# A change to a kernel

A Trainium2 kernel in Tile. Each change is traced through the code before it is run; then its result is given, and at the end why.

## The inputs

From the reference program:

~~~python
kernel_name = 'mk_seq_preln_d1_jaxref_r4_7d0c1f'
~~~

The reference program's inputs, by name, type and shape:

~~~text
L0_attn_dense: float32 [4, 1024, 256]
L0_attn_adj_rows: int32 [32768]
L0_attn_adj_cols: int32 [32768]
L0_attn_adj_vals: float32 [32768]
L0_attn_wq: float32 [256, 64]
L0_attn_wk: float32 [256, 64]
L0_attn_wv_w: float32 [256, 256]
L0_attn_wv_b: float32 [256]
L0_attn_qkv_w: float32 [256, 1536]
L0_attn_out_w: float32 [512, 256]
L0_attn_out_b: float32 [256]
L0_attn_conv_w: float32 [8, 1, 33, 1]
L0_ffn_Wr: float32 [8, 256]
L0_ffn_W1: float32 [8, 1024, 256]
L0_ffn_W2: float32 [8, 256, 1024]
L0_ffn_W3: float32 [8, 1024, 256]
~~~

## The kernel

This version passes the check below. Parts that the changes do not touch are left out, as marked.

~~~python
from contextlib import ExitStack, nullcontext
import concourse.bass as bass
import concourse.tile as tile
from concourse import bass_isa, mybir
from concourse.masks import make_identity
from concourse._compat import with_exitstack
F32 = mybir.dt.float32
BF16 = mybir.dt.bfloat16
I32 = mybir.dt.int32
AF = mybir.ActivationFunctionType
ALU = mybir.AluOpType
AX = mybir.AxisListType
PSUM = bass.MemoryType.PSUM
DRAM = bass.MemoryType.DRAM
P = 128
B, N, D = 4, 1024, 256
NT = N // P
KD = D // P
H, DH, M = 8, 64, 64
NP = H // 2
# ... lines 21 to 23 left out
E = 32768
EC = E // P
CC = 88
EG = 8
DQ = 64
PL = 2
REST = 8
KB = 22
NX, FF = 8, 1024
NF = FF // P
NR = NX - 1
REG = B * N
NS = B * N // P + NR
# ... lines 37 to 42 left out
def tile_kernel(
# ... lines 44 to 52 left out
    wv_b: bass.AP,
    qkv_w: bass.AP,
    out_w: bass.AP,
    out_b: bass.AP,
    conv_rev: bass.AP,
    wr_t: bass.AP,
    w1_t: bass.AP,
    w2_t: bass.AP,
    w3_t: bass.AP,
    out: bass.AP,
):
    nc = tc.nc
    mm = nc.tensor.matmul
    def pool(name, bufs=1, **kw):
        return tc.tile_pool(name=name, bufs=bufs, **kw)
    const = ctx.enter_context(pool("const"))
    main = ctx.enter_context(pool("main", 8))
# ... lines 70 to 80 stand in the diff
    nc.gpsimd.memset(eps, EPS)
    ones = const.tile([P, P], F32, name="ones")
    nc.gpsimd.memset(ones, 1.0)
    iota_i = const.tile([P, P], I32, name="iota_i")
    nc.gpsimd.iota(iota_i, pattern=[[1, P]], base=0, channel_multiplier=0)
    iota = const.tile([P, P], F32, name="iota")
    nc.vector.tensor_copy(iota, iota_i)
    desc = const.tile([P, NX - 1], F32, name="desc")
    nc.vector.tensor_scalar(desc, iota[:, : NX - 1], -1.0, float(NX - 1), ALU.mult, ALU.add)
    identb = const.tile([P, P], BF16, name="identb")
    nc.vector.tensor_copy(identb, ident)
    def norm_stats(xt, t, what):
        mv = main.tile([P, B, 2], F32, tag="mv", name=f"mv{what}{t}", bufs=2)
        for b in range(B):
            st = main.tile([P, 6], F32, tag="st", name=f"st{what}{t}_{b}", bufs=4)
            nc.vector.bn_stats(st, xt[:, b, :])
            nc.vector.bn_aggr(mv[:, b, :], st)
        rstd = main.tile([P, B], F32, tag="rstd" + what, name=f"rstd{what}{t}")
        nmr = main.tile([P, B], F32, tag="nmr" + what, name=f"nmr{what}{t}")
        std = main.tile([P, B], F32, tag="std", name=f"std{what}{t}", bufs=2)
        nc.scalar.activation(std, mv[:, :, 1], AF.Sqrt, bias=eps)
        nc.vector.reciprocal(rstd, std)
        nc.vector.scalar_tensor_tensor(nmr, mv[:, :, 0], -1.0, rstd, ALU.mult, ALU.mult)
        return rstd, nmr
    def evac(i, dst, src, scale=None):
        if i % 2:
            if scale is None:
                nc.scalar.copy(dst, src)
            else:
                nc.scalar.activation(dst, src, AF.Copy, scale=scale)
        elif scale is None:
# ... lines 112 to 118 stand in the diff
    conv_d = dram.tile([H, P * (CW + 1)], F32, name="conv_d")
    edges_end = ctx.enter_context(ExitStack())
    ed = edges_end.enter_context(pool("edges"))
    row_lo = ed.tile([P, EC], BF16, name="row_lo")
# ... lines 123 to 128 stand in the diff
    qkT = ed.tile([P, N], F32, name="qkT")
    keys = [ed.tile([P, EC], F32, name=f"key{i}") for i in range(3)]
    packed = [ed.tile([P, CC], F32, name=f"packed{i}") for i in range(3)]
    cell = ed.tile([P, CC], I32, name="cell")
    pval = ed.tile([P, CC], F32, name="pval")
    most = ed.tile([P, 1], F32, name="most")
    over = ed.tile([P, 1], I32, name="over")
    one_lo = ed.tile([P, CC // 4, 32, 4], BF16, name="one_lo")
    one_hi = ed.tile([P, 32, CC], BF16, name="one_hi")
    def split3(dst, src, tmp):
        for i in range(3):
            nc.vector.tensor_copy(dst(i), src)
# ... lines 141 to 147 stand in the diff
        nc.vector.tensor_scalar(place, rows_i, P - 1, None, ALU.bitwise_and)
        nc.vector.tensor_copy(row_lo, place)
        nc.vector.tensor_scalar(place, rows_i, 7, None, ALU.arith_shift_right)
        nc.vector.tensor_copy(row_hi, place)
        nc.vector.tensor_scalar(rf, rows_i, 0.0, float(N - 1), ALU.max, ALU.min)
        nc.vector.tensor_tensor(rin, rf, rows_i, ALU.is_equal)
        cf, neg = wide("cf"), wide("neg")
        nc.vector.tensor_scalar(neg, vals, 0.0, None, ALU.not_equal)
        nc.vector.tensor_tensor(rin, rin, neg, ALU.mult)
        nc.vector.tensor_scalar(neg, cols_i, 0.0, float(N), ALU.is_lt, ALU.mult)
        nc.vector.tensor_tensor(cf, cols_i, neg, ALU.add)
        nc.vector.tensor_scalar(cf, cf, 0.0, float(N - 1), ALU.max, ALU.min)
        nc.vector.tensor_scalar(neg, cf, float(N - 1), None, ALU.is_equal)
        nc.vector.tensor_tensor(neg, neg, rin, ALU.mult)
        nc.vector.tensor_tensor(rin, rin, neg, ALU.subtract)
        n = et.tile([P, 1], F32, name="n")
# ... lines 164 to 171 stand in the diff
        for i, key in enumerate(keys):
            if i:
                bits = vals.bitcast(I32)
                if i == 1:
                    nc.vector.tensor_scalar(
                        what, bits, 16, 0xFFFF, ALU.arith_shift_right, ALU.bitwise_and
                    )
                else:
                    nc.vector.tensor_scalar(what, bits, 0xFFFF, None, ALU.bitwise_and)
            nc.vector.tensor_tensor(what, what, place, ALU.bitwise_or)
            nc.vector.tensor_tensor(key.bitcast(I32), what, mask, ALU.bitwise_and)
        nc.vector.tensor_tensor(neg, neg, vals, ALU.mult)
        split3(lambda i: last3[:, i], neg, neg)
# ... lines 185 to 188 left out
    def value(val, picked, b):
        _, b1, b2 = (s.bitcast(I32) for s in picked)
# ... lines 191 to 216 left out
    def edge_hots(et):
        lo, hi = et.tile([P, CC], BF16, name="lo5"), et.tile([P, CC], BF16, name="hi5")
        b = et.tile([P, CC], I32, name="hb")
        none = et.tile([P, CC], F32, name="hnone")
        b0 = packed[0].bitcast(I32)
        nc.vector.tensor_scalar(none, packed[0], 0.0, float(N * N), ALU.is_equal, ALU.mult)
        nc.vector.tensor_scalar(b, b0, 31, None, ALU.bitwise_and)
        nc.vector.tensor_tensor(lo, b, none, ALU.add)
        nc.vector.tensor_scalar(b, b0, 5, 31, ALU.logical_shift_right, ALU.bitwise_and)
        nc.vector.tensor_copy(hi, b)
        shape = [P, CC // 4, 32, 4]
        nc.vector.tensor_tensor(
            one_lo, lo.rearrange("p (g e) -> p g e", e=4).unsqueeze(2).to_broadcast(shape),
            iota_x[:, 0:32, 0:4].unsqueeze(1).to_broadcast(shape), ALU.is_equal,
        )
        shape = [P, 32, CC // 8, 8]
        nc.vector.tensor_tensor(
            one_hi.rearrange("p r (g e) -> p r g e", e=8),
            hi.rearrange("p (g e) -> p g e", e=8).unsqueeze(1).to_broadcast(shape),
            iota_x[:, 0:32, 0:8].unsqueeze(2).to_broadcast(shape), ALU.is_equal,
        )
    def edge_last(et, ps, gs):
        for g in gs:
            cs = slice(g * 16, g * 16 + 16)
            oh = et.tile([P, P, 16], BF16, tag="ohl", name=f"ohl{g}")
            nc.vector.tensor_tensor(
                oh, row_lo[:, cs].unsqueeze(1).to_broadcast([P, P, 16]), iota_x, ALU.is_equal
            )
            hi = et.tile([P, NT, 16], BF16, tag="hil", name=f"hil{g}")
            nc.vector.tensor_tensor(
                hi, row_hi[:, cs].unsqueeze(1).to_broadcast([P, NT, 16]), iota_x[:, 0:NT, :],
                ALU.is_equal,
            )
            rt = et.tile([P, 3, NT, 16], BF16, tag="rtl", name=f"rtl{g}")
            shape = [P, 3, NT, 16]
            nc.vector.tensor_tensor(
                rt, last3[:, :, cs].unsqueeze(2).to_broadcast(shape),
                hi.unsqueeze(1).to_broadcast(shape), ALU.mult,
            )
            pb = ps.tile([P, 512], F32, tag="ps", name=f"pl3_{g}")
            for i in range(16):
                mm(pb[:, 0 : 3 * NT], lhsT=oh[:, :, i],
                   rhs=rt[:, :, :, i].rearrange("p k h -> p (k h)"), start=(i == 0), stop=(i == 15))
            pbv = pb[:, 0 : 3 * NT].rearrange("p (k h) -> p h k", h=NT)
            if g:
                add = et.tile([P, NT], F32, tag="ladd", name=f"ladd{g}", bufs=2)
                nc.vector.tensor_reduce(add, pbv, AX.X, ALU.add)
                nc.vector.tensor_tensor(lastv, lastv, add, ALU.add)
            else:
                nc.vector.tensor_reduce(lastv, pbv, AX.X, ALU.add)
    iota_x = ed.tile([P, P, 16], BF16, name="iota_x")
    nc.vector.tensor_copy(iota_x, iota.unsqueeze(2).to_broadcast([P, P, 16]))
    with ExitStack() as at:
        wp = at.enter_context(pool("aw"))
# ... lines 271 to 307 stand in the diff
                nc.sync.dma_start(
# ... lines 309 to 324 stand in the diff
        nc.gpsimd.memset(near, 1.0)
        L = N // M
        nc.gpsimd.affine_select(
            out=near, in_=near, pattern=[[P, 4], [-L, 32]], compare_op=ALU.is_ge, fill=0.0,
            base=0, channel_multiplier=1,
        )
        nc.gpsimd.affine_select(
            out=near, in_=near, pattern=[[-P, 4], [L, 32]], compare_op=ALU.is_ge, fill=0.0,
            base=L - 1, channel_multiplier=-1,
        )
        jbd = ap.tile([P, P], F32, name="jbd", bufs=1)
        nc.gpsimd.memset(jbd, 0.0)
        nc.gpsimd.memset(jbd[0:64, 0:64], 1.0)
        nc.gpsimd.memset(jbd[64:128, 64:128], 1.0)
        qbd = ap.tile([P, NP, B, P], F32, name="qbd", bufs=1)
        kbd = ap.tile([P, NP, P], F32, name="kbd", bufs=1)
        xbd = wp.tile([P, NP, P], F32, name="xbd")
# ... lines 342 to 372 stand in the diff
        pT = ap.tile([P, KD, B, M], F32, name="pT", bufs=1)
        pt = ps.tile([P, KD, B, M], F32, tag="ps", name="ptl")
        for b in range(B):
            if b % 2:
                nc.scalar.activation(pl_x[:, b], pool_x[0:M, b], AF.Identity, bias=mean_l[:, b : b + 1])
            else:
                nc.vector.tensor_scalar(pl_x[:, b], pool_x[0:M, b], mean_l[:, b : b + 1], None, ALU.add)
# ... lines 380 to 386 stand in the diff
            for g in gs:
# ... lines 388 to 404 stand in the diff
            for i in range(2):
                f0 = i * H * DH + c * P
                for k in range(KD):
                    mm(pl[:, i, :], lhsT=wqk8[:, k, f0 : f0 + P],
                       rhs=pT[:, k].rearrange("p b m -> p (b m)"),
                       start=(k == 0), stop=(k == KD - 1))
            plv = pl.rearrange("p i (b m) -> p i b m", b=B)
            for j in range(2):
                r = slice(64 * j, 64 * j + 64)
                nc.vector.tensor_scalar_mul(qbd[r, c, :, r], plv[r, 0], DH ** -0.5 / L)
                nc.scalar.activation(kbd[r, c, r], plv[r, 1, 0], AF.Copy, scale=1.0 / L)
            nc.scalar.activation(klt[:, c], plv[:, 1], AF.Copy, scale=1.0 / L)
        a2 = ap.tile([P, B * NP, M], F32, name="a2", bufs=1)
        rsum = wp.tile([P, B * NP], F32, name="rsum")
        for h2 in range(2):
            pa2 = ps.tile([P, 8, M], F32, tag="ps", name=f"pa2_{h2}")
# ... lines 421 to 423 left out
            mx = ap.tile([P, 8], F32, tag="mx", name=f"mx2_{h2}")
            nc.vector.tensor_reduce(mx, pa2, AX.X, ALU.max)
            av = a2[:, h2 * 8 : h2 * 8 + 8, :]
            nc.vector.tensor_tensor(av, pa2, mx.unsqueeze(2).to_broadcast([P, 8, M]), ALU.subtract)
            nc.scalar.activation(av, av, AF.Exp)
            sm = ap.tile([P, 8], F32, tag="sm", name=f"sm2_{h2}")
# ... lines 430 to 437 left out
        for h2 in range(2):
# ... lines 439 to 449 left out
        g1 = hw.tile([P, KD, H * M], F32, name="g1")
        g3 = hw.tile([P, KD, H * M], F32, name="g3")
        for k in range(KD):
            for dst, wt, l, scale in ((g3, wT[1], qbd[:, :, 0, :], None), (g1, wT[0], kbd, DH ** -0.5)):
                pg = ps.tile([P, NP, P], F32, tag="ps", name="pg_lm")
# ... lines 455 to 460 left out
            pt = ps.tile([P, NP, P], F32, tag="ps", name=f"pto{k}")
# ... lines 462 to 465 left out
        pw = ps.tile([P, NP, P], F32, tag="ps", name="pwox")
# ... lines 467 to 471 left out
        pw = ps.tile([P, NP, P], F32, tag="ps", name="pbqk")
# ... lines 473 to 483 left out
        def prod(name, lhsT, rhs):
            pz = psz.tile([P, NP, P], F32, tag="pz", name=name)
# ... lines 486 to 491 left out
        pxt = psz.tile([P, NP, P], F32, tag="pz", name="pxt")
# ... lines 493 to 497 left out
        nc.scalar.activation(zT, xbd, AF.Copy, scale=isc)
        stt = nc.vector.scalar_tensor_tensor
        for it in range(PINV):
            psq = prod(f"psq{it}", za, za)
            zu = zt("zu", f"zu{it}")
            stt(zu, za, 7.0, psq, ALU.mult, ALU.subtract)
            if it < PINV - 1:
                sq = zt("sq", f"sq{it}")
                nc.scalar.activation(sq, psq, AF.Copy, scale=0.25)
                zy = zt("zy", f"zy{it}")
                stt(zy, za, 13.0 / 15.0, psq, ALU.mult, ALU.subtract)
                pza = prod(f"pza{it}", sq, zu)
                zn = zt("za", f"za_{it + 1}")
                stt(zn, zy, 3.75, pza, ALU.mult, ALU.add)
            zw = zt("zw", f"zw{it}")
            stt(zw, za, -15.0, id13.unsqueeze(1).to_broadcast([P, NP, P]), ALU.mult, ALU.add)
            nc.vector.tensor_tensor(zw, zw, prod(f"pzu{it}", za, zu), ALU.add)
# ... lines 515 to 520 stand in the diff
            for k in range(KD):
# ... lines 522 to 531 stand in the diff
                cs = slice(n2 * 512, n2 * 512 + 512)
                for k in range(KD):
                    mm(p3[:, cs], lhsT=g3[:, k, c * P : (c + 1) * P], rhs=d0T[:, k, cs],
                       start=(k == 0), stop=(k == KD - 1))
            mx3 = hp.tile([P, 1], F32, tag="mx3", name=f"mx3_{c}")
            nc.vector.tensor_reduce(mx3, p3, AX.X, ALU.max, negate=True)
            e3 = hp.tile([P, N], F32, tag="e3", name=f"e3_{c}", bufs=1)
# ... lines 539 to 551 stand in the diff
                   start=(s == 0), stop=(s == NT - 1))
# ... lines 553 to 580 stand in the diff
        zb = xbd
        nc.vector.tensor_copy(zb, pzb)
        inv.close()
        ep = at.enter_context(pool("edges2", 2))
        for n2 in range(2):
            lo, hi = n2 * 512, n2 * 512 + 512
            for c in range(NP):
                po = ps.tile([P, 512], F32, tag="ps", name=f"po{c}_{n2}")
                mm(po, lhsT=zb[:, c, :], rhs=a1T[:, c, lo:hi], start=True, stop=False)
                for j in range(2):
                    h = 2 * c + j
                    reach = []
                    for s in range(NT):
                        o0 = s * P - CK // 2
                        a, b = max(o0, lo), min(o0 + CW, hi)
                        if a < b:
                            reach.append((s, a, b, a - o0))
# ... lines 598 to 602 left out
        for n2 in range(2):
            cs = slice(n2 * 512, n2 * 512 + 512)
            pq = ps.tile([P, 512], F32, tag="ps", name=f"pqk{n2}")
            for k in range(KD):
                mm(pq, lhsT=wqk[:, k, :], rhs=d0T[:, k, cs], start=(k == 0), stop=False)
            for c in range(NP):
                mm(pq, lhsT=wox[:, c, :], rhs=a1T[:, c, cs], start=False, stop=(c == NP - 1))
            nc.scalar.activation(qkT[:, cs], pq, AF.Identity, bias=bqk)
        for n2 in range(2):
            ts = slice(n2 * 4, n2 * 4 + 4)
            pt = ps.tile([P, 4, P], F32, tag="ps", name=f"ptq{n2}")
            for i in range(4):
                s = n2 * 4 + i
                nc.tensor.transpose(pt[:, i, :], qkT[:, s * P : (s + 1) * P], ident)
            nc.scalar.copy(kn[:, ts], pt[:, :, DQ:])
            nc.vector.tensor_scalar_mul(qn[:, ts], pt[:, :, 0:DQ], 0.125)
        nc.sync.dma_start(out=k_d.rearrange("(t p) d -> p t d", p=P), in_=kn)
        pce = ps.tile([P, 512], F32, tag="ps", name="pce")
# ... lines 621 to 632 stand in the diff
        for h in range(4):
            mm(pn[:, 0:NT], lhsT=spread[:, h, :], rhs=edges[:, :, h], start=(h == 0), stop=False)
        onesb = wp.tile([P, 1], BF16, name="onesb")
        nc.vector.memset(onesb, 1.0)
        av = []
        for c in range(NT):
            av.append(late.tile([P, N], F32, tag="T", name=f"av{c}"))
            for i in range(PL):
                ac = ep.tile([P, N], F32, tag="ac", name=f"ac{c}_{i}") if i else av[c]
                nc.sync.dma_start(out=ac, in_=a_v[i][:, c])
                nz = ep.tile([P, NT, P], BF16, tag="nz", name=f"nz{c}_{i}")
                nc.vector.tensor_scalar(
                    nz.rearrange("p t r -> p (t r)"), ac, 0.0, None, ALU.not_equal
                )
                if i:
                    nc.vector.tensor_tensor(nz, nz, before, ALU.add)
                before = nz
                if i:
                    nc.vector.tensor_tensor(av[c], av[c], ac, ALU.add)
            for t in range(NT):
                mm(pn[:, t : t + 1], lhsT=nz[:, t, :], rhs=onesb,
                   start=False, stop=(c == NT - 1 and t == NT - 1))
# ... lines 655 to 677 stand in the diff
            col4.unsqueeze(2).to_broadcast([P, 4, 32]), ALU.mult,
        )
        lo_t = ep.tile([P, CC // 4, P], BF16, name="lo_t", bufs=1)
        for g in range(0, CC // 4, 8):
            n = min(8, CC // 4 - g)
            pt = ps.tile([P, 8, P], BF16, tag="ps", name=f"plo{g}")
            for i in range(n):
                nc.tensor.transpose(
                    pt[:, i, :], one_lo[:, g + i].rearrange("p l c -> p (l c)"), identb
                )
            nc.scalar.copy(lo_t[:, g : g + n, :], pt[:, 0:n, :])
        hit = ep.tile([P, CC], F32, name="hit", bufs=1)
        for g in range(0, CC, 16):
            n = min(16, CC - g)
            pk = ps.tile([P, 16, 32], F32, tag="ps", name=f"pk{g}")
# ... lines 693 to 696 left out
            hx = ep.tile([P, 16, 32], F32, tag="hx", name=f"hx{g}")
# ... lines 698 to 701 left out
            nc.vector.tensor_reduce(hit[:, g : g + n], hx[:, 0:n, :], AX.X, ALU.add)
        nbad = wp.tile([P, 1], F32, name="nbad")
        nc.vector.tensor_reduce(nbad, hit, AX.X, ALU.add)
        worst = wp.tile([P, 1], F32, name="worst")
        nc.gpsimd.partition_all_reduce(worst, nbad, P, bass_isa.ReduceOp.max)
        nc.vector.tensor_scalar(worst, worst, float(EG), 0.0, ALU.subtract, ALU.max)
        nc.vector.scalar_tensor_tensor(over, most, float(CC), worst, ALU.subtract, ALU.max)
        taken = ep.tile([P, CC], I32, name="taken", bufs=1)
        nc.vector.tensor_scalar(taken, hit, -1.0, None, ALU.mult)
# ... lines 711 to 716 stand in the diff
                mm(px, lhsT=a1T[:, c, t * P : (t + 1) * P], rhs=wo[:, c, :],
                   start=(c == 0), stop=(c == NP - 1))
            nc.vector.tensor_tensor(xg[:, t, :], px, outb, ALU.add)
    rc_ = ctx.enter_context(pool("r", side="right"))
    wpool = ctx.enter_context(pool("w", 2, side="right"))
    ph = ctx.enter_context(pool("ph", 4, space=PSUM))
    po_ = ctx.enter_context(pool("po", 2, space=PSUM))
    pm = ctx.enter_context(pool("pm", 2, space=PSUM))
    latest = [None]
# ... lines 726 to 746 left out
    nc.gpsimd.affine_select(
        out=low, in_=low, pattern=[[1, P]], compare_op=ALU.is_gt, fill=0.0,
        base=0, channel_multiplier=-1,
# ... lines 750 to 760 left out
            pt = pm.tile([P, B, P], F32, tag="pm", name=f"ptv{name}_{k}")
# ... lines 762 to 778 left out
    with ExitStack() as tl:
        sp = tl.enter_context(pool("s", 2))
        tok_i = sp.tile([P, NT * B], I32, name="tok_i", bufs=1)
        nc.gpsimd.iota(tok_i, pattern=[[P, NT], [N, B]], base=0, channel_multiplier=1)
        nc.vector.tensor_copy(tok, tok_i)
        own_i = sp.tile([P, 1], I32, name="own_i", bufs=1)
        nc.gpsimd.iota(own_i, pattern=[[1, 1]], base=0, channel_multiplier=1)
# ... lines 786 to 789 left out
        for rows in meta_d.rearrange("(q p c) w -> q p c w", q=8, p=P):
# ... lines 791 to 796 left out
        def direct(keys, name, acc, first, last):
            def some(what, dt=F32):
                return sp.tile([P, EG], dt, tag="d" + what, name=f"d{what}{name}")
# ... lines 800 to 816 left out
            shape = [P, EG, P]
            nc.vector.tensor_tensor(
                oh, lo.unsqueeze(2).to_broadcast(shape), iota.unsqueeze(1).to_broadcast(shape),
                ALU.is_equal,
            )
            hv = sp.tile([P, EG, NT], F32, tag="hv", name=f"hv{name}")
            shape = [P, EG, NT]
            nc.vector.tensor_tensor(
                hv, hi.unsqueeze(2).to_broadcast(shape),
                iota[:, 0:NT].unsqueeze(1).to_broadcast(shape), ALU.is_equal,
            )
            nc.vector.tensor_tensor(hv, hv, dv.unsqueeze(2).to_broadcast(shape), ALU.mult)
            for i in range(EG):
                kv = sp.tile([P, NT, DQ], F32, tag="kv", name=f"kv{name}_{i}")
                shape = [P, NT, DQ]
                nc.vector.tensor_tensor(
                    kv, hv[:, i, :].unsqueeze(2).to_broadcast(shape),
                    kg[:, i, :].unsqueeze(1).to_broadcast(shape), ALU.mult,
# ... lines 835 to 860 stand in the diff
        dot(term, pg)
        nc.vector.tensor_tensor(ar, ar, term, ALU.add)
        for t in range(2):
            rstd, nmr = stats[t]
            ln = sp.tile([P, B, D], F32, tag="ln", name=f"ln{t}", bufs=1)
            for b in range(B):
                nc.scalar.activation(
                    ln[:, b, :], x[t][:, b, :], AF.Identity, bias=nmr[:, b : b + 1],
                    scale=rstd[:, b : b + 1],
                )
            values(t, turned(sp, ln, f"e{t}"), ph, "ph")
        beyond = nc.values_load(over[0:1, 0:1], min_val=0, max_val=EC)
        with tc.If(beyond > 0):
            pg = ph.tile([P, NT, DQ], F32, tag="ph", name="pg_more")
            more = [packed] * (CC // EG - 1) + [keys] * ((EC - CC) // EG)
# ... lines 876 to 885 left out
        nc.scalar.activation(alpha, ar, AF.Exp, bias=amx, accum_out=asum)
        pt = pm.tile([P, 512], F32, tag="pm", name="ptot")
# ... lines 888 to 897 left out
    def place(t, sel, gate):
        seen = tp.tile([P, B + 1, NR], F32, tag="seen", name=f"seen{t}", bufs=2)
        pt = pm.tile([P, 512], F32, tag="pm", name=f"ppl{t}")
# ... lines 901 to 904 left out
        before = pt[:, 0:w].rearrange("p (b e) -> p b e", b=B)
# ... lines 906 to 930 left out
    def prologue(t):
        rstd, nmr = stats[t]
        xt = x[t]
# ... lines 934 to 965 left out
            pt = pm.tile([P, B, P], F32, tag="pm", name=f"pty{t}_{k}")
# ... lines 967 to 969 left out
        plg = pm.tile([P, 512], F32, tag="pm", name=f"plg{t}")[:, 0 : B * NX].rearrange(
            "p (b e) -> p b e", b=B
        )
# ... lines 973 to 980 left out
        mx, sm = small("gmx", 1), small("gsm", 1)
# ... lines 982 to 1002 left out
    def slots():
# ... lines 1004 to 1031 left out
        shape = [P, NS, NR]
# ... lines 1033 to 1042 left out
        pt = pm.tile([P, 512], F32, tag="pm", name="pmg")
# ... lines 1044 to 1050 left out
    def up(t, hs, fs):
        w1, w3, _ = w_all
        rhs = yT[t].rearrange("p k b n -> p k (b n)")
        for f in fs:
            pa = ph.tile([P, 512], F32, tag="ph", name=f"pa{t}_{f}")
            pb = ph.tile([P, 512], F32, tag="ph", name=f"pb{t}_{f}")
# ... lines 1057 to 1087 left out
        pt = pm.tile([P, KD, P], F32, tag="pm", name=f"pys{s}")
# ... lines 1089 to 1093 left out
    def slot_up(s, w, yst, half):
        w1, w3 = w
        fs = slice(half * 512, half * 512 + 512)
        pa = ph.tile([P, 512], F32, tag="ph", name=f"sa{s}_{half}")
        pb = ph.tile([P, 512], F32, tag="ph", name=f"sb{s}_{half}")
        for dst, wt in ((pa, w1), (pb, w3)):
# ... lines 1100 to 1107 left out
        pt = pm.tile([P, 512], F32, tag="pm", name=f"pht{s}_{half}")
# ... lines 1109 to 1129 left out
    for t in range(NT):
# ... lines 1131 to 1137 left out
        else:
            tab, ids, gate, full = slots()
            rows = {s: slot_rows(s, "ys", y_d) for s in range(3)}
# ... lines 1141 to 1193 left out
def kernel(**inputs):
# ... lines 1195 to 1219 left out
    for name, v in given.items():
        v = np.ascontiguousarray(v)
        arrays[f"in_{name}"] = v
        args.append(nc.dram_tensor(f"in_{name}", v.shape, mybir.dt.from_np(v.dtype), kind="ExternalInput").ap())
    args.append(nc.dram_tensor("out_0", (B, N, D), F32, kind="ExternalOutput").ap())
# ... lines 1225 to 1228 left out
~~~

## The check

Each version is built for the chip and then run in the instruction-level simulator with its race detector on. The run must end, and the outputs must be finite and agree with the reference within bounds. A version can fail by a data race, a semaphore race, a deadlock, NaN or inf, wrong values, a read of memory that it has not written, or a refusal by the build. The simulator fills memory that was never written with NaN and refuses most reads of bytes that still belong to an earlier tile. Tile gives a tile its slot at its first write; tiles of one tag take their slots in the order in which the code first writes them, while other ready work may be reordered; a deadlock over slots is found when the kernel is built. The race detector takes semaphore waits and drains, with what follows from them, as order. Queue order serves between TensorE's matmuls and transposes, except in the row-tile case below; on another engine it does not order a compute instruction's write after an earlier compute instruction's read, whatever the distance. It also counts as data races, when nothing orders them, two engines on one PSUM bank and 32-partition quadrant, reads included; two matmuls from different row tiles of one tiling mode into one bank and quadrant; and two Pool instructions in which different Q7 cores both read or both write the same 16 partitions, the cores being counted from each operand's start partition. A wait on an engine's compute instruction covers its earlier compute instructions. Most reads of SBUF or PSUM bytes last written under another tensor's name are refused, padding included.

## Change 1, to the kernel above

~~~diff
--- before.py
+++ after.py
@@ -70,11 +70,15 @@
     dram = ctx.enter_context(pool("dram", space=DRAM))
     dense_v = dense.rearrange("b (t p) d -> p t b d", p=P)
     out_v = out.rearrange("b (t p) d -> p t b d", p=P)
-    x = []
-    for t in range(NT):
-        xt = main.tile([P, B, D], F32, tag="x", name=f"x{t}")
-        nc.sync.dma_start(out=xt, in_=dense_v[:, t])
-        x.append(xt)
+    xa = const.tile([P, NT, B, D], F32, name="xa")
+    for b in range(B):
+        nc.sync.dma_start(out=xa[:, :, b, :], in_=dense_v[:, :, b, :])
+    x = [xa[:, t] for t in range(NT)]
+    heads, fresh = ExitStack(), ExitStack()
+    hw = heads.enter_context(pool("headsw", side="right"))
+    eb = fresh.enter_context(pool("edgesin", side="right"))
+    zero = eb.tile([P, N // 2], F32, name="zero")
+    nc.gpsimd.memset(zero, 0.0)
     ident = const.tile([P, P], F32, name="ident")
     make_identity(nc, ident)
     eps = const.tile([P, 1], F32, name="eps")
@@ -112,7 +116,7 @@
             nc.vector.tensor_copy(dst, src)
         else:
             nc.vector.tensor_scalar_mul(dst, src, scale)
-    stats, scattered = [], []
+    scattered = []
     xg = const.tile([P, NT, D], F32, name="xg")
     a_d = [dram.tile([N * N, 1], F32, name=f"a_d{i}") for i in range(PL)]
     k_d = dram.tile([N, DQ], F32, name="k_d")
@@ -123,6 +127,7 @@
     row_hi = ed.tile([P, EC], BF16, name="row_hi")
     last3 = ed.tile([P, 3, EC], BF16, name="last3")
     lastv = ed.tile([P, NT], F32, name="lastv")
+    ar = ed.tile([P, NT], F32, name="ar")
     good = ed.tile([P, NT], F32, name="good")
     qn = ed.tile([P, NT, DQ], F32, name="qn")
     kn = ed.tile([P, NT, DQ], F32, name="kn")
@@ -141,7 +146,7 @@
             if i < 2:
                 nc.vector.tensor_tensor(tmp, src, dst(i), ALU.subtract)
                 src = tmp
-    def edge_keys(et, rows_i, cols_i, vals):
+    def edge_keys(et, rows_i, cols_i, vals, slot):
         def wide(name, dt=F32):
             return et.tile([P, EC], dt, name=name, bufs=1)
         place, rf, rin = wide("place", I32), wide("rf"), wide("rin")
@@ -164,8 +169,7 @@
         nc.vector.tensor_reduce(n, rin, AX.X, ALU.add)
         nc.gpsimd.partition_all_reduce(most, n, P, bass_isa.ReduceOp.max)
         mask = cols_i
-        nc.gpsimd.iota(place, pattern=[[-1, EC]], base=EC - 1 + 64, channel_multiplier=0)
-        nc.vector.tensor_scalar(place, place, KB, None, ALU.logical_shift_left)
+        nc.vector.tensor_scalar(place, slot, KB, None, ALU.logical_shift_left)
         nc.vector.tensor_scalar(mask, rin, -1.0, None, ALU.mult)
         what = rows_i
         nc.vector.scalar_tensor_tensor(what, cf, float(N), rf, ALU.mult, ALU.add)
@@ -271,37 +275,18 @@
         ps = at.enter_context(pool("aps", 4, space=PSUM))
         psz = at.enter_context(pool("apz", 2, space=PSUM))
         psw = at.enter_context(pool("apw", 1, space=PSUM))
-        pre, heads, fresh = ExitStack(), ExitStack(), ExitStack()
+        pre = ExitStack()
         ap = pre.enter_context(pool("pre", 2))
-        hw = heads.enter_context(pool("headsw", side="right"))
-        eb = fresh.enter_context(pool("edgesin", side="right"))
         rows_i = eb.tile([P, EC], I32, name="rows_i")
         cols_i = eb.tile([P, EC], I32, name="cols_i")
         vals = eb.tile([P, EC], F32, name="vals")
         for dst, src in ((rows_i, adj_rows), (cols_i, adj_cols), (vals, adj_vals)):
             nc.scalar.dma_start(out=dst, in_=src.rearrange("(p c) -> p c", c=EC))
+        slot = eb.tile([P, EC], I32, name="slot")
+        nc.gpsimd.iota(slot, pattern=[[-1, EC]], base=EC - 1 + 64, channel_multiplier=0)
         qkv_v = qkv_w.rearrange("(k p) f -> p k f", p=P)
         wqk8 = ap.tile([P, KD, 2 * H * DH], F32, name="wqk8", bufs=1)
         nc.scalar.dma_start(out=wqk8, in_=qkv_v[:, :, 0 : 2 * H * DH])
-        wv8 = hw.tile([P, KD, H * DH], F32, name="wv8")
-        nc.scalar.dma_start(out=wv8, in_=qkv_v[:, :, 2 * H * DH :])
-        wo = wp.tile([P, NP, D], F32, name="wo")
-        nc.scalar.dma_start(out=wo, in_=out_w.rearrange("(c p) d -> p c d", p=P))
-        wqk = wp.tile([P, KD, P], F32, name="wqk")
-        nc.scalar.dma_start(out=wqk[:, :, 0:DQ], in_=wq.rearrange("(k p) d -> p k d", p=P))
-        nc.scalar.dma_start(out=wqk[:, :, DQ:], in_=wk.rearrange("(k p) d -> p k d", p=P))
-        outb = const.tile([P, D], F32, name="outb")
-        nc.scalar.dma_start(out=outb, in_=out_b.partition_broadcast(P))
-        outbT = wp.tile([P, KD], F32, name="outbT")
-        nc.scalar.dma_start(out=outbT, in_=out_b.rearrange("(k p) -> p k", p=P))
-        wv_sb = const.tile([P, KD, D], F32, name="wv_sb")
-        nc.scalar.dma_start(out=wv_sb, in_=wv_w.rearrange("(k p) d -> p k d", p=P))
-        wvb = const.tile([P, D], F32, name="wvb")
-        nc.scalar.dma_start(out=wvb, in_=wv_b.partition_broadcast(P))
-        wr_sb = const.tile([P, KD, NX], F32, name="wr_sb")
-        nc.scalar.dma_start(out=wr_sb, in_=wr_t.rearrange("(k p) e -> p k e", p=P))
-        zero = ap.tile([P, N // 2], F32, name="zero", bufs=1)
-        nc.gpsimd.memset(zero, 0.0)
         a_v = [a.rearrange("(c p r) o -> p c (r o)", p=P, r=N) for a in a_d]
         for a in a_v:
             for half in range(2):
@@ -309,16 +294,33 @@
                     out=a[:, :, half * 512 : half * 512 + 512],
                     in_=zero.unsqueeze(1).to_broadcast([P, NT, 512]),
                 )
-        nc.gpsimd.dma_start(
+        wv8 = hw.tile([P, KD, H * DH], F32, name="wv8")
+        nc.sync.dma_start(out=wv8, in_=qkv_v[:, :, 2 * H * DH :])
+        wo = wp.tile([P, NP, D], F32, name="wo")
+        nc.sync.dma_start(out=wo, in_=out_w.rearrange("(c p) d -> p c d", p=P))
+        wqk = wp.tile([P, KD, P], F32, name="wqk")
+        nc.sync.dma_start(out=wqk[:, :, 0:DQ], in_=wq.rearrange("(k p) d -> p k d", p=P))
+        nc.sync.dma_start(out=wqk[:, :, DQ:], in_=wk.rearrange("(k p) d -> p k d", p=P))
+        outb = const.tile([P, D], F32, name="outb")
+        nc.sync.dma_start(out=outb, in_=out_b.partition_broadcast(P))
+        outbT = wp.tile([P, KD], F32, name="outbT")
+        nc.sync.dma_start(out=outbT, in_=out_b.rearrange("(k p) -> p k", p=P))
+        wv_sb = const.tile([P, KD, D], F32, name="wv_sb")
+        nc.sync.dma_start(out=wv_sb, in_=wv_w.rearrange("(k p) d -> p k d", p=P))
+        wvb = const.tile([P, D], F32, name="wvb")
+        nc.sync.dma_start(out=wvb, in_=wv_b.partition_broadcast(P))
+        wr_sb = const.tile([P, KD, NX], F32, name="wr_sb")
+        nc.sync.dma_start(out=wr_sb, in_=wr_t.rearrange("(k p) e -> p k e", p=P))
+        nc.sync.dma_start(
             out=conv_d.rearrange("h (p x) -> p h x", x=CW + 1),
             in_=zero[:, 0 : CW + 1].unsqueeze(1).to_broadcast([P, H, CW + 1]),
         )
-        nc.gpsimd.dma_start(
+        nc.sync.dma_start(
             out=conv_d.rearrange("h (p x) -> p h x", x=CW + 1)[:, :, 0:CK],
             in_=conv_rev.unsqueeze(0).to_broadcast([P, H, CK]),
         )
         band = wp.tile([P, H, CW], F32, name="band")
-        nc.gpsimd.dma_start(
+        nc.sync.dma_start(
             out=band, in_=conv_d[:, 0 : P * CW].rearrange("h (p j) -> p h j", j=CW)
         )
         near = ap.tile([P, 4, 32], F32, name="near", bufs=1)
@@ -342,31 +344,61 @@
         bbd = wp.tile([P, NP, P], F32, name="bbd")
         for z in (qbd, kbd, xbd, bbd):
             nc.gpsimd.memset(z, 0.0)
+        wT = []
+        for i in range(2):
+            wt = ap.tile([P, NP, D], F32, name=f"wT{i}", bufs=1)
+            wT.append(wt)
+            for h2 in range(2):
+                pt = ps.tile([P, 2, D], F32, tag="ps", name=f"ptw{i}_{h2}")
+                for j in range(2):
+                    f0 = i * H * DH + (2 * h2 + j) * P
+                    for k in range(KD):
+                        nc.tensor.transpose(pt[:, j, k * P : (k + 1) * P], wqk8[:, k, f0 : f0 + P], ident)
+                nc.scalar.copy(wt[:, 2 * h2 : 2 * h2 + 2], pt)
+        lane_i = wp.tile([P, 1], I32, name="lane_i")
+        nc.gpsimd.iota(lane_i, pattern=[[1, 1]], base=0, channel_multiplier=1)
         d0T = wp.tile([P, KD, N], F32, name="d0T")
         pool_x = psw.tile([P, B, D], F32, tag="wide", name="pool_x")
         pool_m = psz.tile([P, NP, P], F32, tag="pz", name="pool_m")[:, 0, 0:B]
+        mva = ap.tile([P, B, NT, 2], F32, name="mva", bufs=1)
+        rstda = const.tile([P, NT, B], F32, name="rstda")
+        nmra = const.tile([P, NT, B], F32, name="nmra")
+        stats = [(rstda[:, t], nmra[:, t]) for t in range(NT)]
+        for b in range(B):
+            for t in range(NT):
+                st = main.tile([P, 6], F32, tag="st", name=f"sta{b}_{t}", bufs=4)
+                nc.vector.bn_stats(st, x[t][:, b, :])
+                nc.vector.bn_aggr(mva[:, b, t, :], st)
+            rstd, nmr = rstda[:, :, b], nmra[:, :, b]
+            std = main.tile([P, NT], F32, tag="stda", name=f"stda{b}", bufs=2)
+            nc.scalar.activation(std, mva[:, b, :, 1], AF.Sqrt, bias=eps)
+            nc.vector.reciprocal(rstd, std)
+            nc.vector.scalar_tensor_tensor(nmr, mva[:, b, :, 0], -1.0, rstd, ALU.mult, ALU.mult)
+            gw = ap.tile([P, 2, 4, 32], F32, tag="gw", name=f"gw{b}")
+            shape = [P, 2, 4, 32]
+            nc.gpsimd.tensor_tensor(
+                gw, near.unsqueeze(1).to_broadcast(shape),
+                rstd.rearrange("p (a i) -> p a i", i=4).unsqueeze(3).to_broadcast(shape), ALU.mult,
+            )
+            for t in range(NT):
+                a, i = divmod(t, 4)
+                mm(pool_x[32 * a : 32 * a + 32, b, :], lhsT=gw[:, a, i], rhs=x[t][:, b, :],
+                   start=(i == 0 and b % 2 == 0), stop=(i == 3 and b % 2 == 1))
+            for t in range(NT) if b == 0 else ():
+                d0 = ap.tile([P, D], F32, tag="d0", name=f"d0_{t}")
+                nc.scalar.activation(
+                    d0, x[t][:, 0, :], AF.Identity, bias=nmr[:, t : t + 1], scale=rstd[:, t : t + 1]
+                )
+                pt = ps.tile([P, 512], F32, tag="ps", name=f"ptr{t}")[:, 0 : KD * P].rearrange(
+                    "p (k n) -> p k n", k=KD
+                )
+                for k in range(KD):
+                    nc.tensor.transpose(pt[:, k, :], d0[:, k * P : (k + 1) * P], ident)
+                nc.scalar.copy(d0T[:, :, t * P : (t + 1) * P], pt)
         for t in range(NT):
-            rstd, nmr = norm_stats(x[t], t, "a")
-            stats.append((rstd, nmr))
-            i, rows = t % 4, slice(32 * (t // 4), 32 * (t // 4) + 32)
-            gw = ap.tile([P, B, 32], F32, tag="gw", name=f"gw{t}")
-            shape = [P, B, 32]
-            nc.vector.tensor_tensor(
-                gw, near[:, i].unsqueeze(1).to_broadcast(shape),
-                rstd.unsqueeze(2).to_broadcast(shape), ALU.mult,
-            )
-            for b in range(B):
-                mm(pool_x[rows, b, :], lhsT=gw[:, b, :], rhs=x[t][:, b, :],
-                   start=(i == 0 and b % 2 == 0), stop=(i == 3 and b % 2 == 1))
-            mm(pool_m[rows], lhsT=near[:, i], rhs=nmr, start=(i == 0), stop=(i == 3))
-            d0 = ap.tile([P, D], F32, tag="d0", name=f"d0_{t}")
-            nc.scalar.activation(d0, x[t][:, 0, :], AF.Identity, bias=nmr[:, 0:1], scale=rstd[:, 0:1])
-            pt = ps.tile([P, 512], F32, tag="ps", name=f"ptr{t}")[:, 0 : KD * P].rearrange(
-                "p (k n) -> p k n", k=KD
-            )
-            for k in range(KD):
-                nc.tensor.transpose(pt[:, k, :], d0[:, k * P : (k + 1) * P], ident)
-            nc.scalar.copy(d0T[:, :, t * P : (t + 1) * P], pt)
+            a, i = divmod(t, 4)
+            mm(pool_m[32 * a : 32 * a + 32], lhsT=near[:, i], rhs=nmra[:, t, :],
+               start=(i == 0), stop=(i == 3))
         mean_l = ap.tile([M, B], F32, name="mean_l", bufs=1)
         nc.vector.tensor_copy(mean_l, pool_m[0:M])
         pl_x = ap.tile([M, B, D], F32, name="pl_x", bufs=1)
@@ -380,7 +412,7 @@
             for k in range(KD):
                 nc.tensor.transpose(pt[:, k, b, :], pl_x[:, b, k * P : (k + 1) * P], ident[0:M, 0:M])
         nc.vector.tensor_copy(pT, pt)
-        edge_keys(eb, rows_i, cols_i, vals)
+        edge_keys(eb, rows_i, cols_i, vals, slot)
         fresh.close()
         hp = heads.enter_context(pool("heads", 2, side="right"))
         def picks(gs):
@@ -388,17 +420,6 @@
                 pick(keys, [s[:, g * 8 : g * 8 + 8] for s in packed])
             edge_pack(ed, slice(gs.start * 8, gs.stop * 8))
         picks(range(0, 2))
-        wT = []
-        for i in range(2):
-            wt = ap.tile([P, NP, D], F32, name=f"wT{i}", bufs=1)
-            wT.append(wt)
-            for h2 in range(2):
-                pt = ps.tile([P, 2, D], F32, tag="ps", name=f"ptw{i}_{h2}")
-                for j in range(2):
-                    f0 = i * H * DH + (2 * h2 + j) * P
-                    for k in range(KD):
-                        nc.tensor.transpose(pt[:, j, k * P : (k + 1) * P], wqk8[:, k, f0 : f0 + P], ident)
-                nc.scalar.copy(wt[:, 2 * h2 : 2 * h2 + 2], pt)
         klt = ap.tile([P, NP, B, M], F32, name="klt", bufs=1)
         for c in range(NP):
             pl = ps.tile([P, 2, B * M], F32, tag="ps", name=f"pl{c}")
@@ -515,6 +536,21 @@
             zTn = zt("zT", f"zT_{it + 1}")
             nc.scalar.activation(zTn, prod(f"pzT{it}", zw, zT), AF.Copy, scale=0.25)
             za, zT = zn, zTn
+        spread = wp.tile([32, 4, P], F32, name="spread")
+        nc.vector.memset(spread, 0.0)
+        for h in range(4):
+            nc.vector.tensor_scalar(
+                spread[:, h, 32 * h : 32 * h + 32], ident[0:32, 0:32], -1.0, None, ALU.mult
+            )
+        nc.vector.tensor_scalar(lane_i, lane_i, 3, None, ALU.bitwise_and)
+        lane = wp.tile([P, 1], F32, name="lane")
+        nc.vector.tensor_copy(lane, lane_i)
+        col4 = wp.tile([P, 4], F32, name="col4")
+        nc.vector.tensor_scalar(col4, iota[:, 0:4], lane, None, ALU.is_equal)
+        fan = wp.tile([P, 4, 32, 4], BF16, name="fan")
+        nc.vector.tensor_copy(
+            fan, ident.rearrange("p (h l) -> p h l", l=32).unsqueeze(3).to_broadcast([P, 4, 32, 4])
+        )
         v = wp.tile([P, NT, H * DH], F32, name="v")
         for s in range(NT):
             pv = ps.tile([P, 512], F32, tag="ps", name=f"pv{s}")
@@ -522,10 +558,33 @@
                 mm(pv, lhsT=d0T[:, k, s * P : (s + 1) * P], rhs=wv8[:, k, :],
                    start=(k == 0), stop=(k == KD - 1))
             evac(s, v[:, s, :], pv)
-        picks(range(2, 5))
-        picks(range(5, 8))
-        picks(range(8, CC // 8))
-        edge_hots(ed)
+        a1T = ap.tile([P, NP, N], F32, name="a1T", bufs=1)
+        p1 = {}
+        def score(s):
+            p1[s] = psz.tile([P, H, M], F32, tag="pz", name=f"p1_{s}")
+            for k in range(KD):
+                mm(p1[s].rearrange("p h m -> p (h m)"), lhsT=d0T[:, k, s * P : (s + 1) * P],
+                   rhs=g1[:, k, :], start=(k == 0), stop=(k == KD - 1))
+        def soft(s):
+            mx = hp.tile([P, H], F32, tag="mx", name=f"mx1_{s}")
+            nc.vector.tensor_reduce(mx, p1[s], AX.X, ALU.max, negate=True)
+            a1 = hp.tile([P, H, M], F32, tag="a1", name=f"a1_{s}")
+            sm = hp.tile([P, H], F32, tag="sm", name=f"sm1_{s}")
+            for h in range(H):
+                nc.scalar.activation(a1[:, h, :], p1[s][:, h, :], AF.Exp, bias=mx[:, h : h + 1],
+                                     accum_out=sm[:, h : h + 1])
+            nc.vector.reciprocal(sm, sm)
+            nc.vector.tensor_tensor(a1, a1, sm.unsqueeze(2).to_broadcast([P, H, M]), ALU.mult)
+            if s + 1 < NT:
+                score(s + 1)
+            pt = ps.tile([P, NP, P], F32, tag="ps", name=f"pt1_{s}")
+            for c in range(NP):
+                nc.tensor.transpose(
+                    pt[:, c, :], a1[:, 2 * c : 2 * c + 2, :].rearrange("p j m -> p (j m)"), ident
+                )
+            evac(1, a1T[:, :, s * P : (s + 1) * P], pt)
+        todo = [range(2, 4), range(4, 6), range(6, 8), range(8, CC // 8)]
+        score(0)
         for c in range(NP):
             p3 = psw.tile([P, N], F32, tag="wide", name=f"p3_{c}")
             for n2 in range(2):
@@ -539,13 +598,17 @@
             s3 = hp.tile([P, 1], F32, tag="s3", name=f"s3_{c}")
             nc.scalar.activation(e3, p3, AF.Exp, bias=mx3, accum_out=s3)
             nc.vector.reciprocal(s3, s3)
+            soft(2 * c)
+            edge_last(hp, ps, range(4 * c, 4 * c + 2))
             e3T = hp.tile([P, NT, P], F32, tag="e3T", name=f"e3T{c}", bufs=1)
             for n2 in range(2):
                 pt = ps.tile([P, 4, P], F32, tag="ps", name=f"pt3_{c}_{n2}")
                 for i in range(4):
                     s = n2 * 4 + i
                     nc.tensor.transpose(pt[:, i, :], e3[:, s * P : (s + 1) * P], ident)
-                evac(n2, e3T[:, n2 * 4 : n2 * 4 + 4, :], pt)
+                evac(1, e3T[:, n2 * 4 : n2 * 4 + 4, :], pt)
+            soft(2 * c + 1)
+            edge_last(hp, ps, range(4 * c + 2, 4 * c + 4))
             pb = ps.tile([P, P], F32, tag="ps", name=f"pb{c}")
             for s in range(NT):
                 mm(pb, lhsT=e3T[:, s, :], rhs=v[:, s, c * P : (c + 1) * P],
@@ -553,28 +616,8 @@
             for j in range(2):
                 r = slice(64 * j, 64 * j + 64)
                 nc.vector.tensor_scalar(bbd[r, c, r], pb[r, r], s3[r, :], None, ALU.mult)
-        a1T = ap.tile([P, NP, N], F32, name="a1T", bufs=1)
-        for s in range(NT):
-            p1 = ps.tile([P, H, M], F32, tag="ps", name=f"p1_{s}")
-            for k in range(KD):
-                mm(p1.rearrange("p h m -> p (h m)"), lhsT=d0T[:, k, s * P : (s + 1) * P],
-                   rhs=g1[:, k, :], start=(k == 0), stop=(k == KD - 1))
-            mx = hp.tile([P, H], F32, tag="mx", name=f"mx1_{s}")
-            nc.vector.tensor_reduce(mx, p1, AX.X, ALU.max)
-            a1 = hp.tile([P, H, M], F32, tag="a1", name=f"a1_{s}")
-            nc.vector.tensor_tensor(a1, p1, mx.unsqueeze(2).to_broadcast([P, H, M]), ALU.subtract)
-            nc.scalar.activation(a1, a1, AF.Exp)
-            sm = hp.tile([P, H], F32, tag="sm", name=f"sm1_{s}")
-            nc.vector.tensor_reduce(sm, a1, AX.X, ALU.add)
-            nc.vector.reciprocal(sm, sm)
-            nc.vector.tensor_tensor(a1, a1, sm.unsqueeze(2).to_broadcast([P, H, M]), ALU.mult)
-            pt = ps.tile([P, NP, P], F32, tag="ps", name=f"pt1_{s}")
-            for c in range(NP):
-                nc.tensor.transpose(
-                    pt[:, c, :], a1[:, 2 * c : 2 * c + 2, :].rearrange("p j m -> p (j m)"), ident
-                )
-            evac(1, a1T[:, :, s * P : (s + 1) * P], pt)
-            edge_last(hp, ps, range(2 * s, 2 * s + 2))
+            picks(todo[c])
+        edge_hots(ed)
         heads.close()
         late = ctx.enter_context(pool("late", 8, side="right"))
         pzb = prod("pzb", zT, bbd)
@@ -621,12 +664,6 @@
         for i in range(CC):
             mm(pce[0:32, 0:32], lhsT=one_lo[:, i // 4, :, i % 4], rhs=one_hi[:, :, i],
                start=(i == 0), stop=(i == CC - 1))
-        spread = ep.tile([32, 4, P], F32, name="spread", bufs=1)
-        nc.gpsimd.memset(spread, 0.0)
-        for h in range(4):
-            nc.vector.tensor_scalar(
-                spread[:, h, 32 * h : 32 * h + 32], ident[0:32, 0:32], -1.0, None, ALU.mult
-            )
         edges = wp.tile([32, NT, 4], F32, name="edges")
         nc.vector.tensor_copy(edges.rearrange("p t h -> p (t h)"), pce[0:32, 0:32])
         pn = ps.tile([P, 512], F32, tag="ps", name="pn")
@@ -655,23 +692,12 @@
         nc.vector.tensor_scalar(good, pn[:, 0:NT], -0.5, None, ALU.is_gt)
         bad = wp.tile([P, NT], BF16, name="bad")
         nc.vector.tensor_scalar(bad, pn[:, 0:NT], -0.5, None, ALU.is_lt)
-        fan = ep.tile([P, 4, 32, 4], BF16, name="fan", bufs=1)
-        nc.vector.tensor_copy(
-            fan, ident.rearrange("p (h l) -> p h l", l=32).unsqueeze(3).to_broadcast([P, 4, 32, 4])
-        )
         ptab = ps.tile([P, 512], F32, tag="ps", name="ptab")[:, 0:32].rearrange(
             "p (t h) -> p t h", h=4
         )
         for h in range(4):
             mm(ptab[:, :, h], lhsT=fan[:, h].rearrange("p l c -> p (l c)"), rhs=bad,
                start=(h == 0), stop=(h == 3))
-        lane_i = wp.tile([P, 1], I32, name="lane_i")
-        nc.gpsimd.iota(lane_i, pattern=[[1, 1]], base=0, channel_multiplier=1)
-        nc.vector.tensor_scalar(lane_i, lane_i, 3, None, ALU.bitwise_and)
-        lane = wp.tile([P, 1], F32, name="lane")
-        nc.vector.tensor_copy(lane, lane_i)
-        col4 = wp.tile([P, 4], F32, name="col4")
-        nc.vector.tensor_scalar(col4, iota[:, 0:4], lane, None, ALU.is_equal)
         table = ep.tile([P, 4, 32], BF16, name="table", bufs=1)
         nc.vector.tensor_tensor(
             table, ptab.rearrange("p t h -> p (t h)").unsqueeze(1).to_broadcast([P, 4, 32]),
@@ -711,6 +737,18 @@
         for s3 in packed:
             b = s3.bitcast(I32)
             nc.vector.tensor_tensor(b, b, taken, ALU.bitwise_and)
+        gq = ep.tile([DQ, N], F32, name="gq", bufs=1)
+        for n2 in range(2):
+            pg = ps.tile([P, 512], F32, tag="ps", name=f"pg{n2}")
+            cs = slice(n2 * 512, n2 * 512 + 512)
+            for c in range(NT):
+                mm(pg[0:DQ, :], lhsT=kn[:, c, :], rhs=av[c][:, cs], start=(c == 0), stop=(c == NT - 1))
+            nc.vector.scalar_tensor_tensor(gq[:, cs], pg[0:DQ, :], 0.125, qkT[0:DQ, cs], ALU.mult, ALU.mult)
+        pa = ps.tile([P, 512], F32, tag="ps", name="par")
+        for t in range(NT):
+            mm(pa[:, t : t + 1], lhsT=gq[:, t * P : (t + 1) * P], rhs=ones[0:DQ, 0:1],
+               start=(t == 0), stop=(t == NT - 1))
+        nc.vector.tensor_tensor(ar, pa[:, 0:NT], good, ALU.mult)
         for t in range(NT):
             px = ps.tile([P, D], F32, tag="ps", name=f"px{t}")
             for c in range(NP):
@@ -835,26 +873,13 @@
                 )
                 mm(acc, lhsT=oh[:, i, :], rhs=kv,
                    start=(first and i == 0), stop=(last and i == EG - 1))
-        ar = sp.tile([P, NT], F32, name="ar", bufs=1)
         term = sp.tile([P, NT], F32, name="term", bufs=1)
         lastk = sp.tile([P, P], F32, name="lastk", bufs=1)
         nc.vector.tensor_copy(lastk, ident[:, P - 1 : P].to_broadcast([P, P]))
-        gq = sp.tile([DQ, N], F32, name="gq", bufs=1)
-        for n2 in range(2):
-            pg = ph.tile([P, 512], F32, tag="ph", name=f"pg{n2}")
-            cs = slice(n2 * 512, n2 * 512 + 512)
-            for c in range(NT):
-                mm(pg[0:DQ, :], lhsT=kn[:, c, :], rhs=av[c][:, cs], start=(c == 0), stop=(c == NT - 1))
-            nc.vector.scalar_tensor_tensor(gq[:, cs], pg[0:DQ, :], 0.125, qkT[0:DQ, cs], ALU.mult, ALU.mult)
-        pa = pm.tile([P, 512], F32, tag="pm", name="par")
-        for t in range(NT):
-            mm(pa[:, t : t + 1], lhsT=gq[:, t * P : (t + 1) * P], rhs=ones[0:DQ, 0:1],
-               start=(t == 0), stop=(t == NT - 1))
         pk = pm.tile([P, 512], F32, tag="pm", name="pkl")
         mm(pk[:, 0:DQ], lhsT=lastk, rhs=kn[:, NT - 1, :], start=True, stop=True)
         dot(term, pk[:, 0:DQ].unsqueeze(1).to_broadcast([P, NT, DQ]))
         nc.vector.tensor_tensor(lastv, lastv, term, ALU.mult)
-        nc.vector.tensor_tensor(ar, pa[:, 0:NT], good, ALU.mult)
         nc.vector.tensor_tensor(ar, ar, lastv, ALU.add)
         pg = ph.tile([P, NT, DQ], F32, tag="ph", name="pg_bad")
         direct(packed, "", pg, True, True)
~~~

### Trace

1. Hunks in order.
   - x: eight `main` tiles become `xa` [P,8,4,256] in `const`, filled by four DMAs; `headsw`, `edgesin`, `zero` open earlier.
   - `stats` list removed; `ar` added to `ed`.
   - `edge_keys` takes `slot`.
   - `slot` iota added; weight and conv DMAs go to `nc.sync`.
   - `wT` and `lane_i` move up; statistics run b-outer, with `mva`, `rstda`, `nmra`, `gw` [P,2,4,32].
   - `spread`, `lane`, `col4`, `fan` move from `ep` or later into `wp`.
   - `a1T`, `score`, `soft`: `p1` moves from tag `ps` to `pz`; `edge_last` and `picks` are interleaved with the p3 loop.
   - `gq`, `pg`, `par`, `ar` move from the tail into the attention block.

2. x writers. For b=0 the DMA writes `xa[:, :, 0, :]` from `dense_v[:, :, 0, :]`, both [128,8,256]; b=3 is alike. `x[t]` = `xa[:, t]` is [P,B,D], so `x[t][:, b, :]` names the same element as before, and four DMAs cover all 32 (t,b) pairs. Size: 8·4·256·4 = 32 KiB, equal to eight 4 KiB tiles.

3. Statistics. At b=0, t=0..7 write `mva[:, 0, t, :]`; then `std` [P,8] reads `mva[:, 0, :, 1]`, all eight written. `rstda[:, :, b]` is filled for b=0..3 before the final loop reads `nmra[:, t, :]`. `stats[t]` gives [P,4] views, and `nmr[:, b : b + 1]` in the tail is token tile t, batch b. In the d0 loop `nmr[:, t : t + 1]` is tile t of batch 0. The indices agree with their readers.

4. Does the b-outer order break the written bits of `pool_x`? Each b has 256 fp32, so b=0,1 share bank 0 and b=2,3 bank 1. b=0,t=0 starts on quadrant 0 and clears the bank's bits there; t=1..3 add; t=4 starts quadrant 1. b=1,t=0 has start=False: its columns were cleared and never written since, so it overwrites; t=1..3 add. b=2 starts bank 1, b=3,t=7 stops. The Trainium skill's PSUM page states this: a first matmul clears bank × quadrant, and later groups on disjoint columns overwrite where the bit is clear. No second start falls in an open pair. `pool_m` has one group per quadrant, i=0 start, i=3 stop, N=4. K=128 throughout, so only column tiles differ. Sums intact.

5. `gw` on GpSimd: inputs `near` and `rstd` are SBUF, the output SBUF, three free dims [2,4,32]. `rstd` has t-step 4; "(a i)" with i=4 gives steps 16 and 4. Element (a,i,m) = near[i,m]·rstd[4a+i], which is what `gw[:, a, i]` needs. All operands start at partition 0, so each core keeps its own 16 partitions. Legal and right.

6. `edge_keys`: `place` was iota 319..64 then shifted by 22; now `slot` holds it and the shift writes `place`. 319·2^22 is about 1.34e9, below 2^31. The earlier uses of `place` for `row_lo`, `row_hi` stand ahead of it. `slot` is written by iota before the call and lives in `eb` until `fresh.close()`. Same value.

7. Sync DMAs. `zero` is memset before the fill DMAs. conv_d: zero write, conv_rev write, band read, all through one tracked DRAM tile. Could one queue leave them unordered? Same-queue DMAs are not ordered, as the Trainium skill's DMA page says, but Tile puts semaphores on overlapping accesses to `conv_d`. Does the move off GpSimd lose a cast? `conv_d`, `zero` and `band` are F32; conv_rev's dtype is in left-out lines, and nothing printed points to another dtype. Descriptors: 128·8 short rows over 16 engines, far below 65,535. `zero` is freed at `fresh.close()` only behind its readers.

8. Right-side stack: `headsw`, then `edgesin`; `fresh.close()` pops the upper; `heads` pool opens over `headsw`; `heads.close()` pops both before `late`. Nesting is kept.

9. PSUM: `aps` 4 + `apz` 2 + `apw` one two-bank tile = 8 banks. `p1_s` is [P,8,64] F32 = 2 KiB, one bank. Slot walk for `pz`: score(0) takes a slot after the last `prod` is read; soft(0) reads p1_0, then score(1) takes the other; soft(1) reads p1_1, then score(2) takes p1_0's slot, whose reduce and eight Exp calls come earlier in code. soft(7) scores nothing; `pzb` follows. No circular wait. `p3` has one slot: p3_1 waits for the Exp of p3_0, issued earlier. `e3T` has one slot, released by the pb matmuls of its own c.

10. Softmax values: `mx` is negated, Exp(p1+mx) per head with `accum_out=sm[:, h]` gives the row sum formerly reduced by DVE. All 8 columns of `sm` are written before `reciprocal`. Maximum exponent 0, so no inf. a1T is written for s = 0,1 (c=0) through 6,7 (c=3), all eight before `po` reads.

11. `edge_last`: c=0 gives g 0,1 then 2,3; c=3 gives 12,13 then 14,15; 16·16 = 256 = EC. g=0 is first and writes `lastv`. `picks`: 0-1, then 2-3, 4-5, 6-7, 8-10; CC//8 = 11, none skipped, in order. Slices 16 and 24 wide both occurred before. `edge_hots` now follows the last pick, so `packed[0]` is complete. Indirect writes stay ahead of the `a_v` loads in code.

12. `wT` reads `wqk8` and `ident`, both earlier. `lane_i` is iota'd, masked by 3 later, then `lane`, `col4`: same sequence. `spread` is memset on DVE before its diagonal copies; `fan` reads `ident`. Readers `pn` and `ptab` come later.

13. `gq` block: `kn`, `av[c]`, `qkT`, `good` are written earlier; `av` is by then the list of eight tiles. The stt has one PSUM input, `pg`, and SBUF `qkT[0:DQ]`, both from partition 0. `par`: columns 0..7, start at t=0, the rest overwrite cleared columns. `ar` lies in `ed`, which the tail still reads as it does `lastv`; the tail then adds `lastv` and `term`. Same sum as before.

14. Space: `wp` gains about 3 KiB (`spread` 2, `fan` 1) which `ep` loses; `ep` gains `gq` 4 KiB; the `zero` pool changes by 2 KiB, `gw` adds 1 KiB. The total cannot be formed, since main and several pools are in left-out lines; growth is small.

15. Weighing. No fault was found. The riskiest new access is the start=False write of b=1 in `pool_x` after the reordered b=0 group, closed by `start=(i == 0 and b % 2 == 0)` in the same bank and quadrant; next is `p1` on two `pz` slots, closed by the order of soft and score. The remaining doubt is SBUF room and hidden helpers. The forecast is a pass.

Verdict before the run: it passes the check (chance of passing: 80 in 100).

### Result

The version passed the check.

## Why change 1 passed

A near version read memory that it had not written, or went out of bounds:

~~~text
RuntimeError: Attempt to read data for sbuf tensor packed0_113 (id: 28) accessed memory that's partially uninitialized
~~~

From that version to this one:

~~~diff
--- before.py
+++ after.py
@@ -559,5 +559,4 @@
                    start=(k == 0), stop=(k == KD - 1))
             evac(s, v[:, s, :], pv)
-        edge_hots(ed)
         a1T = ap.tile([P, NP, N], F32, name="a1T", bufs=1)
         p1 = {}
@@ -619,4 +618,5 @@
                 nc.vector.tensor_scalar(bbd[r, c, r], pb[r, r], s3[r, :], None, ALU.mult)
             picks(todo[c])
+        edge_hots(ed)
         heads.close()
         late = ctx.enter_context(pool("late", 8, side="right"))
~~~

The place where it could most easily have broken is the read of `packed[0]` in `edge_hots`: `nc.vector.tensor_scalar(none, packed[0], 0.0, float(N * N), ALU.is_equal, ALU.mult)` takes all CC = 88 columns, and `b0` takes them again. `pick(keys, [s[:, g * 8 : g * 8 + 8] for s in packed])` covers 8 columns per g. Before the head loop only `picks(range(0, 2))` has run, so columns 0 to 15 are written. The rest comes from `picks(todo[c])`: 16-31, 32-47, 48-63, and at c = 3 columns 64-87.

This version calls `edge_hots(ed)` after that loop, so 16 + 16 + 16 + 16 + 24 = 88 columns stand before the read. The near version called it before `a1T`, when 72 columns had no writer yet. Its message, a read of `packed0_113` that is "partially uninitialized", names that tile, and the two versions differ only in the place of this call. Tile orders a read behind writes that precede it in the code; a write that comes later cannot feed it. The rule that decides is the check's: no read of memory not yet written. The written columns follow from the code.

The reordered `pool_x` groups also hold: `start=(i == 0 and b % 2 == 0)` clears each bank and quadrant once, which the Trainium skill's PSUM page allows for groups on disjoint columns.

The trace in hindsight. The forecast was right. Step 11 decided it: it counted the picks through group 10 and placed `edge_hots` after the last one, though step 15 ranked `pool_x` as the riskier place and left this one out.

Step 9 has one false step, "score(0) takes a slot after the last `prod` is read": `pz` has two slots, and the last product `pzT` holds one, so `p1_0` needs only the slot of the product before it, `pzu`. The conclusion of no circular wait stands.

Step 11's "Indirect writes stay ahead" rested on left-out lines, as did the dtype of `conv_rev` in step 7 and the space total in step 14. The pass settles room in SBUF, the build's acceptance and the values for this input; it settles nothing about the chip.

To carry over. When work that fills a tile in column slices is spread over a loop, as `picks(todo[c])` is here, check that every reader of the whole tile comes after the trip that writes the last slice, and add up the slices to the tile's width.
